# A change to a kernel

A Trainium2 kernel in raw Bass. Each change is traced through the code before it is run; then its result is given, and at the end why.

## The inputs

From the reference program:

~~~python
kernel_name = 'mk_flamingo_gated_d2_seqx_r4_f86d08'
~~~

The reference program's inputs, by name, type and shape:

~~~text
x: float32 [16, 100, 256]
ctx_768: float32 [16, 361, 192]
g_xattn: float32 [2]
g_ffn: float32 [2]
L0_xattn_Wq: float32 [256, 256]
L0_xattn_bq: float32 [256]
L0_xattn_Wk: float32 [192, 256]
L0_xattn_bk: float32 [256]
L0_xattn_Wv: float32 [192, 256]
L0_xattn_bv: float32 [256]
L0_xattn_W1: float32 [256, 512]
L0_xattn_b1: float32 [512]
L0_xattn_W2: float32 [512, 256]
L0_xattn_b2: float32 [256]
L0_ffn_Wq: float32 [256, 512]
L0_ffn_bq: float32 [512]
L0_ffn_bn_gamma: float32 [64]
L0_ffn_bn_beta: float32 [64]
L0_ffn_sub_key0: float32 [32, 32]
L0_ffn_sub_key1: float32 [32, 32]
L0_ffn_expert_down: float32 [256, 256]
L0_ffn_expert_up: float32 [256, 256]
L1_xattn_Wq: float32 [256, 512]
L1_xattn_Wk: float32 [192, 512]
L1_xattn_Wv: float32 [192, 512]
L1_xattn_Wo: float32 [512, 256]
L1_xattn_bo: float32 [256]
L1_ffn_w1: float32 [8, 256, 1024]
L1_ffn_w2: float32 [8, 1024, 256]
~~~

## The kernel

This version passes the check below. Parts that the changes do not touch are left out, as marked.

~~~python
from contextlib import ExitStack
import concourse.bass as bass
from concourse import mybir
F32 = mybir.dt.float32
BF16 = mybir.dt.bfloat16
F32R = mybir.dt.float32r
ALU = mybir.AluOpType
ACT = mybir.ActivationFunctionType
AX = mybir.AxisListType
B, S, D = 16, 100, 256
M, DC = 361, 192
DT = DC - 128
# ... lines 13 to 15 left out
H1, D1 = 8, 64
HID = 512
MSTART = [0, 128, M - 128]
OVERLAP = 2 * 128 - MSTART[2]
TOP, NKEY, NEXP = 4, 32, 256
WK = B * 4
EPS = 1e-5
TINY = 1e-24
def program(nc, x, ctxT, g_xattn, g_ffn, Wq0, bq0, Wk0, bk0, Wv0, bv0, W1, b1, W2, b2, Wqf, bqf, gamma, beta,
            key0, key1, downT, up, Wq1, Wk1, Wv1, Wo1, bo1, w1T, w2, out):
    with ExitStack() as stack:
# ... lines 27 to 31 left out
        def bank(n, *dims, parts=128, dt=F32):
            size = 1
            for d in dims:
                size *= d
            ap = psum[0:parts, n, 0:size] if dt == F32 else psum[0:parts, n, :].bitcast(dt)[:, 0:size]
            if len(dims) == 1:
                return ap
            names = " ".join("abc"[:len(dims)])
            return ap.rearrange(f"p ({names}) -> p {names}", **{n: d for n, d in zip("abc", dims)})
# ... lines 41 to 48 left out
        ident = sb("ident", [128, 128]); identb = sb("identb", [128, 128], BF16)
# ... lines 50 to 59 left out
        xs = sb("xs", [S, B, D])
        hidden = sb("hidden", [S, B, NEXP])
        qall = sb("qall", [128, 4, B * S])
        qstat = sb("qstat", [128, 4, B, 6])
        prod = sb("prod", [128, 2, D])
# ... lines 65 to 67 left out
        xl = sb("xl", [S, 2, D]); xT = sb("xT", [128, 2, S]); xT2 = sb("xT2", [128, 2, S])
        mx = sb("mx", [S, H0]); parts = sb("parts", [S, 2, 96], BF16); mxb = sb("mxb", [96, 2, 8, S], BF16)
        prob = sb("prob", [128, 2, 3, 4, S])
# ... lines 71 to 82 left out
        v0 = sb1("v0", [128, 3, H0, 32])
# ... lines 84 to 101 left out
        def need(eng, s, value):
            if not isinstance(value, int) or value > 0:
                eng.wait_ge(s, value)
# ... lines 105 to 140 left out
        def load_context(eng, b, done):
            eng.dma_start(ctx[:, 0, 0:M], ctxT[b, 0:128, :]).then_inc(done, 16)
            for i in range(2):
                eng.dma_start(ctx[64 * i:64 * i + 64, 1, 0:M], ctxT[b, 128:DC, :]).then_inc(done, 16)
        wstage = qall[:].rearrange("p c n -> p (c n)")[:, 0:2 * 1536].rearrange("p (k n) -> p k n", k=2)
        with nc.Block() as block:
            @block.sync
            def _(sp):
                sp.dma_start(xs[:], x.rearrange("b s d -> s b d")).then_inc(x_loaded, 16)
# ... lines 150 to 189 left out
                def next_context(b):
                    sp.wait_ge(ctx_lo, b)
                    sp.wait_ge(ctx_mix, b)
                    load_context(sp, b, ctx_loaded)
# ... lines 194 to 209 left out
            def _(pool):
# ... lines 211 to 214 left out
                nc.gpsimd.memset(ctx[:, :, M:MP], 0.0).then_inc(padded, 1)
# ... lines 216 to 237 left out
                for i in range(2):
                    nc.gpsimd.tensor_tensor(quads[:, i, :], quads[:, i, :], quads[:, i + 2, :], ALU.add).then_inc(halves, 1)
                pool.wait_ge(halves, 2)
                nc.gpsimd.tensor_tensor(pairmask[:], quads[:, 0, :], quads[:, 1, :], ALU.add).then_inc(halves, 1)
# ... lines 242 to 247 left out
                nc.gpsimd.tensor_scalar(gb2[:], b2b[:], tgate[0:S, 0:1], None, ALU.mult).then_inc(consts_ready, 1)
                nc.gpsimd.tensor_scalar(gbo[:], bo1b[:], tgate[0:S, 1:2], None, ALU.mult).then_inc(consts_ready, 1)
                nc.gpsimd.tensor_scalar(bv0m[:], bv0b[:], lastmask[:], None, ALU.mult).then_inc(consts_ready, 1)
                pool.wait_ge(consts_ready, 6)
                def root1(b):
                    pool.wait_ge(ln1_var, b + 1)
                    nc.gpsimd.tensor_tensor(vare[:, 0, :], mv[:, 0, 1:2], eps[:], ALU.add).then_inc(ln1_eps, 1)
                    pool.wait_ge(ln1_eps, b + 1)
                    nc.gpsimd.tensor_tensor(rstd[:, 0, :], vare[:, 0, :], half[0:S, :], ALU.pow).then_inc(ln1_rstd, 1)
                def bias_residual(b):
                    pool.wait_ge(xl1_ready, b + 1)
                    nc.gpsimd.tensor_tensor(xs[:, b, :], xs[:, b, :], gb2[:], ALU.add).then_inc(biased, 1)
                def mask_queries(b):
                    bk, n = ring("q", b - 1)
                    pool.wait_ge(ring_free[bk], n + 1)
                    nc.gpsimd.tensor_tensor(
                        qm[:], qT[:].unsqueeze(2).broadcast_to([128, 2, 2, S]),
                        pairmask[:].unsqueeze(1).unsqueeze(3).broadcast_to([128, 2, 2, S]), ALU.mult).then_inc(q_masked, 1)
                    pool.wait_ge(q_hi, b + 1)
                    nc.gpsimd.tensor_tensor(qlo[:], qm[:], qhi[:].bitcast(F32), ALU.subtract).then_inc(q_lo, 1)
                def step(b, p, attn, after, more):
# ... lines 269 to 271 left out
                    if after:
                        t = b - 1
                        pool.wait_ge(ln2_var, t + 1)
                        nc.gpsimd.tensor_tensor(vare[:, 1, :], mv[:, 1, 1:2], eps[:], ALU.add).then_inc(ln2_eps, 1)
# ... lines 276 to 286 left out
            def _(act):
                act.wait_ge(loaded, NLOADED)
                nc.scalar.activation(tgate[:], gate[:], ACT.Tanh).then_inc(gates_ready, 1)
# ... lines 290 to 293 left out
                def drain_tail(name, b, dst, src, func=ACT.Copy):
# ... lines 295 to 300 left out
                def drain_xT(b):
                    bk, n = ring("xT", b - 1)
                    act.wait_ge(ring_full[bk], n + 1)
                    nc.scalar.activation(xT[:], bank(bk, 2, S), ACT.Copy).then_inc(ring_free[bk], 1)
# ... lines 305 to 307 left out
                def step(b, p, attn, after, more):
                    t = b - 1
                    if after:
                        drain_tail("oT", t, oT[:, 0:2, :], bank(7, 2, S))
# ... lines 312 to 319 left out
                    if after:
                        drain_tail("x2T", t, xT2[:], bank(7, 2, S))
# ... lines 322 to 324 left out
                    if after:
                        drain_tail("down", t, hidden[:, t, :], bank(7, NEXP, parts=S))
                    if attn:
                        for i in range(12):
                            sb_, n = stb(f"t{i}", b)
                            act.wait_ge(st_full[sb_], n + 1)
                            nc.scalar.activation(prob[:, i // 3 % 2, i % 3, :, :], bank(4 + sb_, 4, S), ACT.Exp,
                                                 scale=D0 ** -0.5).then_inc(st_free[sb_], 1)
# ... lines 333 to 335 left out
                        nc.scalar.activation(oTp[:], bank(6, 4, S), ACT.Copy).then_inc(o_free, 1)
# ... lines 337 to 343 left out
            def _(dve):
# ... lines 345 to 355 left out
                def norm(b, k, stat_sem, var_sem, rstd_sem, ready):
                    carry()
                    nc.vector.bn_stats(stat[:, k, :], xs[:, b, :]).then_inc(stat_sem, 1)
                    dve.wait_ge(stat_sem, b + 1)
                    carry()
                    nc.vector.bn_aggr(mv[:, k, :], stat[:, k, :]).then_inc(var_sem, 1)
                def norm_apply(b, k, rstd_sem, ready):
                    dve.wait_ge(rstd_sem, b + 1)
                    nc.vector.tensor_scalar(xl[:, k, :], xs[:, b, :], mv[:, k, 0:1], rstd[:, k, :], ALU.subtract,
                                            ALU.mult).then_inc(ready, 1)
                def key_remainder(b, c):
                    bk, n = ring(f"k{c}", b - 1)
                    dve.wait_ge(k_hi, 2 * b + c + 1)
                    nc.vector.scalar_tensor_tensor(klo[:, c, :], bank(bk, MP), bk0s[:, c:c + 1], khi[:, c, :].bitcast(F32),
                                                   ALU.add, ALU.subtract).then_inc(ring_free[bk], 1)
                def bias_queries(b):
                    bk, n = ring("q", b - 1)
                    dve.wait_ge(ring_full[bk], n + 1)
                    nc.vector.tensor_tensor(qT[:], bank(bk, 2, S), bq0s[:].unsqueeze(2).broadcast_to([128, 2, S]),
                                            ALU.add).then_inc(ring_free[bk], 1)
                def step(b, p, attn, after, more):
                    t = b - 1
                    def drain_values(mc):
# ... lines 379 to 381 left out
                        if mc < 2:
                            nc.vector.tensor_tensor(v0[:, mc, :, 0:D0], src, bv0b[:].rearrange("p (h d) -> p h d", h=H0),
                                                    ALU.add).then_inc(ring_free[bk], 1)
                        else:
                            nc.vector.scalar_tensor_tensor(v0[:, mc, :, 0:D0], src, lastmask[:],
                                                           bv0m[:].rearrange("p (h d) -> p h d", h=H0), ALU.mult,
                                                           ALU.add).then_inc(ring_free[bk], 1)
                    def maxima(i):
                        bk, n = ring(f"s{i}", b)
                        dve.wait_ge(ring_full[bk], n + 1)
                        nc.vector.reduce_max(mx[:, i:i + 1], bank(bk, M, parts=S), AX.X).then_inc(ring_free[bk], 1)
                    def split(c):
# ... lines 394 to 396 left out
                        nc.vector.tensor_copy(parts[:, c, 0:8], mx[:, 8 * c:8 * c + 8]).then_inc(parts_hi, 1)
# ... lines 398 to 400 left out
                    def spread(c):
                        dve.wait_ge(tail_full, tail(f"m{c}", t) + 1)
                        nc.vector.tensor_tensor(mxb[:, c, :, :],
                                                bank(7, S, parts=96, dt=BF16).unsqueeze(1).broadcast_to([96, 8, S]),
                                                partmask[:].unsqueeze(2).broadcast_to([96, 8, S]), ALU.mult).then_inc(tail_free, 1)
                    if attn:
                        drain_values(0)
                    if after:
# ... lines 409 to 412 left out
                        nc.vector.tensor_tensor(o[:, 0:D].rearrange("p (h d) -> p h d", h=H0), nat[:, :, 0:D0],
                                                rden[:].unsqueeze(2).broadcast_to([S, H0, D0]), ALU.mult).then_inc(tail_free, 1)
# ... lines 415 to 419 left out
                    if after:
                        dve.wait_ge(tail_full, tail("h", t) + 1)
                        nc.vector.tensor_tensor(h[:], bank(7, HID, parts=S), b1b[:], ALU.add).then_inc(tail_free, 1)
# ... lines 423 to 425 left out
                    if attn:
                        bk, n = ring("prod", b)
                        dve.wait_ge(ring_full[bk], n + 1)
                        if isinstance(b, int) and b == 0:
                            nc.vector.tensor_copy(prod[:], bank(bk, 2, D)).then_inc(ring_free[bk], 1)
                        else:
                            nc.vector.tensor_tensor(prod[:], bank(bk, 2, D), prod[:], ALU.add).then_inc(ring_free[bk], 1)
# ... lines 433 to 435 left out
                    if after:
                        dve.wait_ge(tail_full, tail("y", t) + 1)
                        dve.wait_ge(biased, t + 1)
                        nc.vector.scalar_tensor_tensor(xs[:, t, :], bank(7, D, parts=S), tgate[0:S, 0:1], xs[:, t, :],
                                                       ALU.mult, ALU.add).then_inc(tail_free, 1)
# ... lines 441 to 459 left out
                    if after:
                        dve.wait_ge(tail_full, tail("qf", t) + 1)
                        nc.vector.tensor_tensor(qall[:, :, bass.ts(t, S)], bank(7, 4, S), bqfs[:].unsqueeze(2).broadcast_to([128, 4, S]),
                                                ALU.add).then_inc(tail_free, 1)
# ... lines 464 to 486 left out
            def _(pe):
# ... lines 488 to 520 left out
                def step(b, p, attn, after, more):
# ... lines 522 to 524 left out
                    def scores(*heads):
                        for i in heads:
                            bk, n = ring(f"s{i}", b)
                            need(pe, ring_free[bk], n)
                            c, hd = divmod(i, 8)
                            nc.tensor.matmul(bank(bk, MP, parts=S), qstack[:, p, c, hd // 2, hd % 2, :], kstack[:, p, c, hd // 2, :],
                                             start=True, stop=True).then_inc(ring_full[bk], 1)
                    def put_parts(c):
                        open_tail(f"m{c}")
                        pe.wait_ge(parts_ready, 2 * b + c + 1)
                        nc.tensor.transpose(bank(7, S, parts=96, dt=BF16), parts[:, c, :], identb[0:S, 0:S]).then_inc(tail_full, 1)
                    def tscores(i):
                        g, mc = divmod(i, 3)
                        c = g // 2
                        hs = slice(4 * (g % 2), 4 * (g % 2) + 4)
                        if mc == 0 and g % 2 == 0:
                            pe.wait_ge(tail_free, tail(f"m{c}", t) + 1)
                        k, n = stb(f"t{i}", b)
                        need(pe, st_free[k], n)
                        dst = bank(4 + k, 4 * S)
                        nc.tensor.matmul(dst, negones[:], mxb[:, c, hs, :].rearrange("p h s -> p (h s)"), start=True, stop=False)
                        for a in range(2):
                            q = 2 * (g % 2) + a
                            last = nc.tensor.matmul(dst[:, 2 * S * a:2 * S * a + 2 * S], kstack[:, p, c, q, chunk[mc]],
                                                    qstack[:, p, c, q, :, :].rearrange("p a s -> p (a s)"), start=False, stop=a == 1)
                        last.then_inc(st_full[k], 1)
                    def values(i):
                        g, mc = divmod(i, 3)
# ... lines 553 to 561 left out
                    def values_of(mc):
                        project(f"v{mc}", b, lambda k: bank(k, D), [(cparts[:, x, chunk[mc]], wctx[:, w, VAL0]) for w, x in PASSES])
# ... lines 564 to 626 left out
                    if after:
                        open_tail("qf")
                        for mo in range(4):
                            for k in range(2):
                                last = nc.tensor.matmul(bank(7, 4, S)[:, mo, :], wqf[:, k, 128 * mo:128 * mo + 128], xT2[:, k, :],
                                                        start=k == 0, stop=k == 1)
                        last.then_inc(tail_full, 1)
                    if attn:
                        scores(10, 11)
                    if more:
                        transpose_x(b + 1)
                    if after:
                        open_tail("down")
                        for k in range(2):
                            last = nc.tensor.matmul(bank(7, NEXP, parts=S), xT2[:, k, :], downs[:, k, :], start=k == 0, stop=k == 1)
                        last.then_inc(tail_full, 1)
                    if attn:
                        scores(12)
                    if more:
                        queries(b + 1)
                    if attn:
                        put_parts(0)
                        scores(13, 14, 15)
                        for mc in range(3):
                            bk, n = ring(f"v{mc}", b)
                            pe.wait_ge(ring_free[bk], n + 1)
                        for i in range(12):
                            if i == 4:
                                put_parts(1)
                            tscores(i)
# ... lines 657 to 670 left out
        ups = sb("ups", [128, 2, D]); wq1 = sb("wq1", [128, 2, HID]); wo1 = sb("wo1", [128, 4, D])
# ... lines 672 to 675 left out
        with nc.Block() as block:
            @block.sync
            def _(sp):
                for w, src in ((ups, up), (wq1, Wq1), (wo1, Wo1)):
# ... lines 680 to 682 left out
            def _(act):
                nc.scalar.activation(hidden[:], hidden[:], ACT.Gelu).then_inc(gelu_done, 1)
                act.wait_ge(gelu_done, 1)
            @block.tensor
            def _(pe):
# ... lines 688 to 692 left out
                nc.tensor.transpose(bank(2, 128), keyd[:], ident[:]).then_inc(keyT_full, 1)
            @block.gpsimd
            def _(pool):
# ... lines 696 to 698 left out
                nc.gpsimd.tensor_scalar(varq[:], varq[:], EPS, None, ALU.add).then_inc(rstdq_eps, 1)
# ... lines 700 to 702 left out
            def _(dve):
# ... lines 704 to 712 left out
                then(nc.vector.reduce_sum(mean[:], bank(0, 4), AX.X))
                then(nc.vector.tensor_scalar(dev[:], agg[:, :, 0], mean[:], None, ALU.subtract))
                then(nc.vector.tensor_tensor(dev[:], dev[:], dev[:], ALU.mult))
                then(nc.vector.tensor_tensor(spreads[:], dev[:], agg[:, :, 1], ALU.add))
                then(nc.vector.tensor_tensor(keysq[:], keys[:], keys[:], ALU.mult))
                then(nc.vector.reduce_sum(keyn[:], keysq[:], AX.X))
                nc.vector.tensor_scalar(keyn[:], keyn[:], TINY, None, ALU.max).then_inc(keyn_ready, 1)
                then(nc.vector.memset(keyd[:], 0.0))
                dve.wait_ge(spread_summed, 1)
                nc.vector.reduce_sum(varq[:], bank(1, 4), AX.X).then_inc(varq_ready, 1)
                dve.wait_ge(keyr_ready, 1)
                for i in range(4):
                    q = slice(32 * i, 32 * i + 32)
                    nc.vector.tensor_scalar(keyd[q, q], keys[q, :], keyr[q, :], None, ALU.mult).then_inc(keyd_ready, 1)
                dve.wait_ge(rstdq_ready, 1)
                then(nc.vector.tensor_tensor(qscale[:], rstdq[:], gam[:], ALU.mult))
                then(nc.vector.tensor_tensor(mean[:], mean[:], qscale[:], ALU.mult))
# ... lines 730 to 732 left out
        kT1 = sb("kT1", [128, 4, M]); v1 = sb("v1", [128, 3, H1, D1 + 1]); qz1 = sb("qz1", [128, 4, 2, S])
        rden1 = sb("rden1", [S, H1])
        qn = sb("qn", [128, 4, S]); qsq = sb("qsq", [128, 4, S]); n2s = sb("n2s", [S, 16]); rn = sb("rn", [S, 16])
# ... lines 736 to 738 left out
        prb = sb("prb", [S, 8, 2, NKEY]); outer = sb("outer", [S, 8, NEXP]); wt = sb("wt", [S, NEXP]); beyond = sb("beyond", [S, 1])
        gw = sb("gw", [S, NEXP]); gT = sb("gT", [128, 2, S])
        ctx3_loaded = sem("ctx3_loaded"); ctx3_hi = sem("ctx3_hi"); ctx3_lo = sem("ctx3_lo"); ctx3_mix = sem("ctx3_mix")
        masks_ready = sem("masks_ready"); v1_ones = sem("v1_ones"); stored = sem("stored")
        a_full = [sem(f"a_full{i}") for i in range(2)]
        a_free = [sem(f"a_free{i}") for i in range(2)]
        t_full = [sem(f"t_full{i}") for i in range(2)]
        t_free = [sem(f"t_free{i}") for i in range(2)]
        pv_full = [sem(f"pv_full{i}") for i in range(2)]
        pv_free = [sem(f"pv_free{i}") for i in range(2)]
        f_full = sem("f_full"); f_free = sem("f_free"); r_full = sem("r_full"); r_free = sem("r_free")
        ln3_stat = sem("ln3_stat"); ln3_var = sem("ln3_var"); ln3_eps = sem("ln3_eps"); ln3_rstd = sem("ln3_rstd"); xl3_ready = sem("xl3_ready")
        ln4_stat = sem("ln4_stat"); ln4_var = sem("ln4_var"); ln4_eps = sem("ln4_eps"); ln4_rstd = sem("ln4_rstd"); xl4_ready = sem("xl4_ready")
        hi3 = sem("parts_hi3"); parts3 = sem("parts_ready3"); biased3 = sem("biased3"); rden1_ready = sem("rden1_ready")
        qn_ready = sem("qn_ready"); qsq_ready = sem("qsq_ready"); rn_ready = sem("rn_ready"); expo_ready = sem("expo_ready")
# ... lines 754 to 771 stand in the diff
            step(0, True, False, True, True)
            with eng.Fori(1, B - 2) as b:
                step(b, True, True, True, True)
            step(B - 2, True, True, True, False)
            step(B - 1, True, True, False, False)
            step(B, False, True, False, False)
        with nc.Block() as block:
            @block.sync
            def _(sp):
                def store(t):
                    sp.wait_ge(r_free, r3("out", t) + 1)
                    sp.dma_start(out[t], xs[:, t, :]).then_inc(stored, 16)
                load_context(sp, 0, ctx3_loaded)
                with sp.Fori(1, B) as b:
                    sp.wait_ge(ctx3_lo, b)
                    sp.wait_ge(ctx3_mix, b)
                    load_context(sp, b, ctx3_loaded)
                    store(b - 1)
                store(B - 1)
                sp.wait_ge(stored, 16 * B)
            @block.gpsimd
            def _(pool):
                nc.gpsimd.memset(score[:], FILL).then_inc(masks_ready, 1)
                nc.gpsimd.memset(v1[:], 1.0).then_inc(v1_ones, 1)
                pool.wait_ge(v1_ones, 1)
                nc.gpsimd.affine_select(out=v1[:, 2, :, :].rearrange("p h d -> p (h d)"), in_=v1[:, 2, :, :].rearrange("p h d -> p (h d)"),
                                        compare_op=ALU.is_ge, fill=0.0, base=-OVERLAP, pattern=[[0, H1 * (D1 + 1)]],
                                        channel_multiplier=1).then_inc(masks_ready, 1)
                def root(b, k, var, eps_added, ready):
                    pool.wait_ge(var, b + 1)
                    nc.gpsimd.tensor_tensor(vare[:, k, :], mv[:, k, 1:2], eps[:], ALU.add).then_inc(eps_added, 1)
                    pool.wait_ge(eps_added, b + 1)
# ... lines 804 to 817 stand in the diff
                        root(m, 0, ln3_var, ln3_eps, ln3_rstd)
                    if mix:
                        split_lo(pool, b + 1, ctx3_hi, ctx3_lo)
                    if choose:
                        pool.wait_ge(outer_ready, f + 1)
                        nc.gpsimd.tensor_tensor(outer[:, 0:4, :], outer[:, 0:4, :], outer[:, 4:8, :], ALU.add).then_inc(halved, 1)
                        pool.wait_ge(halved, 2 * f + 1)
                        nc.gpsimd.tensor_tensor(outer[:, 0:2, :], outer[:, 0:2, :], outer[:, 2:4, :], ALU.add).then_inc(halved, 1)
                        pool.wait_ge(halved, 2 * f + 2)
                        nc.gpsimd.tensor_tensor(wt[:], outer[:, 0, :], outer[:, 1, :], ALU.add).then_inc(wt_ready, 1)
                steps(pool, step)
            @block.scalar
            def _(act):
                def drain(name, b, dst, src, func=ACT.Copy, **kw):
                    k, n = a3(name, b)
                    act.wait_ge(a_full[k], n + 1)
                    nc.scalar.activation(dst, src(k), func, **kw).then_inc(a_free[k], 1)
                def step(b, attn, after, mix, choose):
                    t, m, f = b - 1, b + 1, b + 2
                    if choose:
# ... lines 838 to 878 stand in the diff
                def carry():
                    nc.vector.memset(scratch[:], 0.0)
                dve.wait_ge(masks_ready, 2)
                def norm(b, k, stat_sem, var_sem):
                    carry()
                    nc.vector.bn_stats(stat[:, k, :], xs[:, b, :]).then_inc(stat_sem, 1)
                    dve.wait_ge(stat_sem, b + 1)
                    carry()
                    nc.vector.bn_aggr(mv[:, k, :], stat[:, k, :]).then_inc(var_sem, 1)
                def norm_apply(b, k, rstd_sem, ready):
                    dve.wait_ge(rstd_sem, b + 1)
                    nc.vector.tensor_scalar(xl[:, k, :], xs[:, b, :], mv[:, k, 0:1], rstd[:, k, :], ALU.subtract,
                                            ALU.mult).then_inc(ready, 1)
                def step(b, attn, after, mix, choose):
                    t, m, f = b - 1, b + 1, b + 2
                    if after:
                        for i in range(2):
                            dve.wait_ge(pv_full[i], t + 1)
                            src = bank(4 + i, 4, D1 + 1, parts=S)
                            nc.vector.reciprocal(rden1[:, 4 * i:4 * i + 4], src[:, :, D1]).then_inc(rden1_ready, 1)
                            dve.wait_ge(rden1_ready, 2 * t + i + 1)
                            nc.vector.tensor_tensor(o[:, D * i:D * i + D].rearrange("p (h d) -> p h d", h=4), src[:, :, 0:D1],
                                                    rden1[:, 4 * i:4 * i + 4].unsqueeze(2).broadcast_to([S, 4, D1]),
                                                    ALU.mult).then_inc(pv_free[i], 1)
                    if attn:
                        k, n = a3("q", b)
                        dve.wait_ge(a_full[k], n + 1)
# ... lines 906 to 911 stand in the diff
                        nc.vector.scalar_tensor_tensor(xs[:, t, :], bank(7, D, parts=S), tgate[0:S, 1:2], xs[:, t, :], ALU.mult,
# ... lines 913 to 944 stand in the diff
                        split_mix(dve, b + 1, ctx3_hi, ctx3_mix)
                    if choose:
                        dve.wait_ge(f_full, f3("sc", b) + 1)
                        dve.wait_ge(rn_ready, f + 1)
                        nc.vector.tensor_tensor(score[:, :, 0:NKEY], bank(6, 16, NKEY, parts=S), rn[:].unsqueeze(2).broadcast_to([S, 16, NKEY]),
                                                ALU.mult).then_inc(f_free, 1)
                        dve.wait_ge(f_free, f3("sc", b) + 1)
# ... lines 952 to 962 left out
                        nc.vector.scalar_tensor_tensor(kept[:], marked[:, :, 0:NKEY], TAKEN / 2, expo[:], ALU.is_ge,
                                                       ALU.mult).then_inc(kept_ready, 1)
                        dve.wait_ge(kept_ready, f + 1)
                        nc.vector.reduce_sum(den[:], kept[:], AX.X).then_inc(den_ready, 1)
                        dve.wait_ge(den_ready, f + 1)
                        nc.vector.reciprocal(rdn[:], den[:]).then_inc(rdn_ready, 1)
                        dve.wait_ge(rdn_ready, f + 1)
                        nc.vector.tensor_tensor(prb[:].rearrange("p h s k -> p (h s) k"), kept[:], rdn[:].unsqueeze(2).broadcast_to([S, 16, NKEY]),
                                                ALU.mult).then_inc(prb_ready, 1)
                        dve.wait_ge(prb_ready, f + 1)
                        nc.vector.tensor_tensor(outer[:].rearrange("p h (i j) -> p h i j", i=8),
# ... lines 974 to 986 stand in the diff
                def step(b, attn, after, mix, choose):
                    t, m, f = b - 1, b + 1, b + 2
                    def project(name, dst, pairs):
                        k, n = a3(name, b)
                        need(pe, a_free[k], n)
                        for j in range(len(pairs)):
                            last = nc.tensor.matmul(dst(k), pairs[j][0], pairs[j][1], start=j == 0, stop=j == len(pairs) - 1)
                        last.then_inc(a_full[k], 1)
                    def keys_of(c):
# ... lines 996 to 1004 stand in the diff
                                             stop=False)
                            for c in range(2):
                                last = nc.tensor.matmul(dst[:, 2 * S * c:2 * S * c + 2 * S], kT1[:, 2 * g + c, chunk[mc]],
                                                        qz1[:, 2 * g + c, :, :].rearrange("p h s -> p (h s)"), start=False, stop=c == 1)
                            last.then_inc(t_full[i % 2], 1)
                    def attend(g):
                        need(pe, pv_free[g], b)
                        for i in (3 * g + 1, 3 * g + 2):
                            pe.wait_ge(t_free[i % 2], 3 * b + i // 2 + 1)
                        for j in range(4):
                            for mc in range(3):
# ... lines 1016 to 1025 stand in the diff
                            pe.wait_ge(pv_free[i], t + 1)
                        for k in range(4):
# ... lines 1028 to 1069 stand in the diff
                        for c in range(4):
                            last = nc.tensor.matmul(bank(6, 4, 4, parts=S)[:, c, :], qsq[:, c, :], ones4[:], start=True, stop=True)
                        last.then_inc(f_full, 1)
                    if mix:
                        need(pe, f_free, f3("gT", b))
                        pe.wait_ge(gw_ready, m + 1)
                        for k in range(2):
# ... lines 1077 to 1109 stand in the diff
_INS = ["x", "ctxT", "g_xattn", "g_ffn", "L0_xattn_Wq", "L0_xattn_bq", "L0_xattn_Wk", "L0_xattn_bk", "L0_xattn_Wv", "L0_xattn_bv",
        "L0_xattn_W1", "L0_xattn_b1", "L0_xattn_W2", "L0_xattn_b2", "L0_ffn_Wq", "L0_ffn_bq", "L0_ffn_bn_gamma", "L0_ffn_bn_beta",
        "L0_ffn_sub_key0", "L0_ffn_sub_key1", "downT", "L0_ffn_expert_up", "L1_xattn_Wq", "L1_xattn_Wk", "L1_xattn_Wv",
        "L1_xattn_Wo", "L1_xattn_bo", "w1T", "w2"]
def kernel(**inputs):
    import numpy as _np
# ... lines 1116 to 1123 left out
    laid["w1T"] = laid["L1_ffn_w1"].transpose(0, 2, 1).reshape(B, 128, 4, D)
    laid["w2"] = laid["L1_ffn_w2"].reshape(B, 128, 4, D)
# ... lines 1126 to 1131 left out
    args.append(nc.dram_tensor("out_0", (B, S, D), _mybir.dt.float32, kind="ExternalOutput").ap())
# ... lines 1133 to 1135 left out
~~~

## The check

Each version is built for the chip and then run in the instruction-level simulator with its race detector on. The run must end, and the outputs must be finite and agree with the reference within bounds. A version can fail by a data race, a semaphore race, a deadlock, NaN or inf, wrong values, a read of memory that it has not written, or a refusal by the build. The simulator fills memory that was never written with NaN and refuses most reads of bytes that still belong to an earlier tile. The race detector takes semaphore waits and drains, with what follows from them, as order. Queue order serves between TensorE's matmuls and transposes, except in the row-tile case below; on another engine it does not order a compute instruction's write after an earlier compute instruction's read, whatever the distance. It also counts as data races, when nothing orders them, two engines on one PSUM bank and 32-partition quadrant, reads included; two matmuls from different row tiles of one tiling mode into one bank and quadrant; and two Pool instructions in which different Q7 cores both read or both write the same 16 partitions, the cores being counted from each operand's start partition. A wait on an engine's compute instruction covers its earlier compute instructions. Most reads of SBUF or PSUM bytes last written under another tensor's name are refused, padding included.

## Change 1, to the kernel above

~~~diff
--- before.py
+++ after.py
@@ -754,18 +754,18 @@
         top_ready = sem("top_ready"); floor_set = sem("floor_set"); marked_ready = sem("marked_ready"); kept_ready = sem("kept_ready")
         den_ready = sem("den_ready"); rdn_ready = sem("rdn_ready"); prb_ready = sem("prb_ready"); outer_ready = sem("outer_ready")
         halved = sem("halved"); wt_ready = sem("wt_ready"); beyond_ready = sem("beyond_ready"); wt_whole = sem("wt_whole"); gw_ready = sem("gw_ready")
-        A3 = {n: i for i, n in enumerate(["k0", "k1", "q", "k2", "k3", "v0", "v1"] + [f"s{i}" for i in range(H1)] + ["v2"])}
-        R3 = {n: i for i, n in enumerate(["m", "oT", "y", "x4T", "out"])}
+        A3 = {n: i for i, n in enumerate(["k0", "k1", "q", "k2", "k3", "v0", "v1", "v2"] + [f"s{i}" for i in range(H1)])}
+        R3 = ["oT", "y", "x4T", "out", "m"]
+        F3 = ["n2", "gT", "y2", "sc", "x3T"]
         def a3(name, b):
             return A3[name] % 2, b * (len(A3) // 2) + A3[name] // 2
         def f3(name, b):
             if not isinstance(b, int):
-                return 6 + 5 * b + ["x3T", "n2", "gT", "sc", "y2"].index(name)
-            uses = [(s, n) for s in range(-2, B) for n, on in
-                    (("x3T", s >= 0), ("n2", s < B - 2), ("gT", -1 <= s < B - 1), ("sc", s < B - 2), ("y2", -1 <= s < B - 1)) if on]
+                return 7 + 5 * b + F3.index(name)
+            uses = [(s, n) for s in range(-2, B) for n in F3 if (s < B - 2 if n in ("n2", "sc") else -1 <= s < B - 1)]
             return uses.index((b, name))
-        def r3(name, b):
-            return b * len(R3) + R3[name]
+        def r3(name, t):
+            return 1 + t * len(R3) + R3.index(name)
         def steps(eng, step):
             step(-2, False, False, False, True)
             step(-1, False, False, True, True)
@@ -804,14 +804,15 @@
                     nc.gpsimd.tensor_tensor(rstd[:, k, :], vare[:, k, :], half[0:S, :], ALU.pow).then_inc(ready, 1)
                 def step(b, attn, after, mix, choose):
                     t, m, f = b - 1, b + 1, b + 2
-                    if attn:
-                        pool.wait_ge(xl3_ready, b + 1)
-                        nc.gpsimd.tensor_tensor(xs[:, b, :], xs[:, b, :], gbo[:], ALU.add).then_inc(biased3, 1)
-                    if after:
-                        root(t, 1, ln4_var, ln4_eps, ln4_rstd)
                     if choose:
                         pool.wait_ge(qn_ready, f + 1)
                         nc.gpsimd.tensor_tensor(qsq[:], qn[:], qn[:], ALU.mult).then_inc(qsq_ready, 1)
+                    if attn:
+                        pool.wait_ge(xl3_ready, b + 1)
+                        nc.gpsimd.tensor_tensor(xs[:, b, :], xs[:, b, :], gbo[:], ALU.add).then_inc(biased3, 1)
+                    if after:
+                        root(t, 1, ln4_var, ln4_eps, ln4_rstd)
+                    if choose:
                         pool.wait_ge(f_free, f3("n2", b) + 1)
                         nc.gpsimd.tensor_tensor(rn[:], n2s[:], half[0:S, :].broadcast_to([S, 16]), ALU.pow).then_inc(rn_ready, 1)
                     if mix:
@@ -838,41 +839,44 @@
                         nc.scalar.activation(qn[:], qall[:, :, bass.ts(f, S)], ACT.Identity, scale=qscale[:],
                                              bias=qshift[:]).then_inc(qn_ready, 1)
                     if attn:
-                        drain("k0", b, kT1[:, 0, :], lambda k: bank(k, M))
+                        for c in range(2):
+                            drain(f"k{c}", b, kT1[:, c, :], lambda k: bank(k, M))
                     if after:
                         act.wait_ge(r_full, r3("oT", t) + 1)
                         nc.scalar.activation(oT[:], bank(7, 4, S), ACT.Copy).then_inc(r_free, 1)
                     if attn:
-                        act.wait_ge(f_full, f3("x3T", b) + 1)
-                        nc.scalar.activation(xT[:], bank(6, 2, S), ACT.Copy).then_inc(f_free, 1)
-                        for c in range(1, 4):
+                        for c in range(2, 4):
                             drain(f"k{c}", b, kT1[:, c, :], lambda k: bank(k, M))
-                    if after:
-                        act.wait_ge(r_full, r3("x4T", t) + 1)
-                        nc.scalar.activation(xT2[:], bank(7, 2, S), ACT.Copy).then_inc(r_free, 1)
-                    if attn:
                         act.wait_ge(masks_ready, 2)
                         for mc in range(2):
                             drain(f"v{mc}", b, v1[:, mc, :, 0:D1], lambda k: bank(k, H1, D1), ACT.Identity)
                     if mix:
                         act.wait_ge(f_full, f3("gT", b) + 1)
                         nc.scalar.activation(gT[:], bank(6, 2, S), ACT.Copy).then_inc(f_free, 1)
-                    def probabilities(g):
-                        for mc in range(3):
-                            i = 3 * g + mc
-                            act.wait_ge(t_full[i % 2], 3 * b + i // 2 + 1)
-                            nc.scalar.activation(prob[:, g, mc, :, :], bank(2 + i % 2, 4, S), ACT.Exp,
-                                                 scale=D1 ** -0.5).then_inc(t_free[i % 2], 1)
                     if attn:
                         drain("v2", b, v1[:, 2, :, 0:D1], lambda k: bank(k, H1, D1), ACT.Identity, scale=lastmask[:])
-                        probabilities(0)
                     if mix:
                         split_hi(act, b + 1, ctx3_loaded, ctx3_hi)
+                    if after:
+                        act.wait_ge(r_full, r3("x4T", t) + 1)
+                        nc.scalar.activation(xT2[:], bank(7, 2, S), ACT.Copy).then_inc(r_free, 1)
+                    def probabilities(*chunks):
+                        for i in chunks:
+                            act.wait_ge(t_full[i % 2], 3 * b + i // 2 + 1)
+                            nc.scalar.activation(prob[:, i // 3, i % 3, :, :], bank(2 + i % 2, 4, S), ACT.Exp,
+                                                 scale=D1 ** -0.5).then_inc(t_free[i % 2], 1)
+                    if attn:
+                        probabilities(0, 1)
+                    if mix:
+                        act.wait_ge(f_full, f3("x3T", b) + 1)
+                        nc.scalar.activation(xT[:], bank(6, 2, S), ACT.Copy).then_inc(f_free, 1)
+                    if attn:
+                        probabilities(2)
                     if choose:
                         act.wait_ge(f_free, f3("sc", b) + 1)
                         nc.scalar.activation(expo[:], score[:, :, 0:NKEY], ACT.Exp).then_inc(expo_ready, 1)
                     if attn:
-                        probabilities(1)
+                        probabilities(3, 4, 5)
                 steps(act, step)
             @block.vector
             def _(dve):
@@ -906,6 +910,12 @@
                         nc.vector.tensor_tensor(qz1[:], bank(k, 4, S).unsqueeze(2).broadcast_to([128, 4, 2, S]),
                                                 headmask1[:].unsqueeze(1).unsqueeze(3).broadcast_to([128, 4, 2, S]),
                                                 ALU.mult).then_inc(a_free[k], 1)
+                    if mix:
+                        dve.wait_ge(beyond_ready, m + 1)
+                        dve.wait_ge(wt_ready, m + 1)
+                        nc.vector.tensor_tensor(wt[:, NEXP - 1:NEXP], wt[:, NEXP - 1:NEXP], beyond[:], ALU.add).then_inc(wt_whole, 1)
+                        dve.wait_ge(wt_whole, m + 1)
+                        nc.vector.tensor_tensor(gw[:], wt[:], hidden[:, m, :], ALU.mult).then_inc(gw_ready, 1)
                     if after:
                         dve.wait_ge(r_full, r3("y", t) + 1)
                         dve.wait_ge(biased3, t + 1)
@@ -913,32 +923,41 @@
                                                        ALU.add).then_inc(r_free, 1)
                         dve.wait_ge(r_free, r3("y", t) + 1)
                         norm(t, 1, ln4_stat, ln4_var)
+                    if choose:
+                        dve.wait_ge(f_full, f3("n2", b) + 1)
+                        nc.vector.tensor_scalar(n2s[:], bank(6, 16, parts=S), TINY, None, ALU.max).then_inc(f_free, 1)
+                    if after:
                         norm_apply(t, 1, ln4_rstd, xl4_ready)
+                    def maxima(*heads):
+                        for i in heads:
+                            k, n = a3(f"s{i}", b)
+                            dve.wait_ge(a_full[k], n + 1)
+                            nc.vector.reduce_max(mx[:, i:i + 1], bank(k, M, parts=S), AX.X).then_inc(a_free[k], 1)
+                    if attn:
+                        maxima(0, 1)
+                    if mix:
+                        dve.wait_ge(f_full, f3("y2", b) + 1)
+                        nc.vector.scalar_tensor_tensor(xs[:, m, :], bank(6, D, parts=S), tgate[0:S, 2:3], xs[:, m, :], ALU.mult,
+                                                       ALU.add).then_inc(f_free, 1)
+                        dve.wait_ge(f_free, f3("y2", b) + 1)
+                        norm(m, 0, ln3_stat, ln3_var)
+                    if attn:
+                        maxima(2, 3)
+                    if mix:
+                        norm_apply(m, 0, ln3_rstd, xl3_ready)
+                    if after:
                         dve.wait_ge(r_full, r3("out", t) + 1)
                         nc.vector.scalar_tensor_tensor(xs[:, t, :], bank(7, D, parts=S), tgate[0:S, 3:4], xs[:, t, :], ALU.mult,
                                                        ALU.add).then_inc(r_free, 1)
-                    if mix:
-                        dve.wait_ge(beyond_ready, m + 1)
-                        dve.wait_ge(wt_ready, m + 1)
-                        nc.vector.tensor_tensor(wt[:, NEXP - 1:NEXP], wt[:, NEXP - 1:NEXP], beyond[:], ALU.add).then_inc(wt_whole, 1)
-                        dve.wait_ge(wt_whole, m + 1)
-                        nc.vector.tensor_tensor(gw[:], wt[:], hidden[:, m, :], ALU.mult).then_inc(gw_ready, 1)
-                    if choose:
-                        dve.wait_ge(f_full, f3("n2", b) + 1)
-                        nc.vector.tensor_scalar(n2s[:], bank(6, 16, parts=S), TINY, None, ALU.max).then_inc(f_free, 1)
-                    if attn:
-                        for i in range(H1):
-                            k, n = a3(f"s{i}", b)
-                            dve.wait_ge(a_full[k], n + 1)
-                            nc.vector.reduce_max(mx[:, i:i + 1], bank(k, M, parts=S), AX.X).then_inc(a_free[k], 1)
+                    if attn:
+                        maxima(4, 5, 6, 7)
                         for i in (H1 - 2, H1 - 1):
                             k, n = a3(f"s{i}", b)
                             dve.wait_ge(a_free[k], n + 1)
                         nc.vector.tensor_copy(parts[:, 0, 0:8], mx[:, 0:8]).then_inc(hi3, 1)
                         dve.wait_ge(hi3, b + 1)
                         nc.vector.tensor_tensor(parts[:, 0, 32:40], mx[:, 0:8], parts[:, 0, 0:8], ALU.subtract).then_inc(parts3, 1)
-                    if attn:
-                        dve.wait_ge(r_full, r3("m", b) + 1)
+                        dve.wait_ge(r_full, r3("m", t) + 1)
                         nc.vector.tensor_tensor(mxb[:, 0, :, :], bank(7, S, parts=96, dt=BF16).unsqueeze(1).broadcast_to([96, 8, S]),
                                                 partmask[:].unsqueeze(2).broadcast_to([96, 8, S]), ALU.mult).then_inc(r_free, 1)
                     if mix:
@@ -974,13 +993,6 @@
                                                 prb[:, :, 0, 0:8].unsqueeze(3).broadcast_to([S, 8, 8, NKEY]),
                                                 prb[:, :, 1, :].unsqueeze(2).broadcast_to([S, 8, 8, NKEY]), ALU.mult).then_inc(outer_ready, 1)
                         nc.vector.reduce_sum(beyond[:], prb[:, :, 0, 8:NKEY], AX.XY).then_inc(beyond_ready, 1)
-                    if mix:
-                        dve.wait_ge(f_full, f3("y2", b) + 1)
-                        nc.vector.scalar_tensor_tensor(xs[:, m, :], bank(6, D, parts=S), tgate[0:S, 2:3], xs[:, m, :], ALU.mult,
-                                                       ALU.add).then_inc(f_free, 1)
-                        dve.wait_ge(f_free, f3("y2", b) + 1)
-                        norm(m, 0, ln3_stat, ln3_var)
-                        norm_apply(m, 0, ln3_rstd, xl3_ready)
                 steps(dve, step)
             @block.tensor
             def _(pe):
@@ -996,9 +1008,9 @@
                         project(f"k{c}", lambda k: bank(k, MP), [(wctx[:, w, KEY1.start + 128 * c:KEY1.start + 128 * c + 128], cparts[:, x, :]) for w, x in PASSES])
                     def values_of(mc):
                         project(f"v{mc}", lambda k: bank(k, HID), [(cparts[:, x, chunk[mc]], wctx[:, w, VAL1]) for w, x in PASSES])
-                    def probabilities(g):
-                        for mc in range(3):
-                            i = 3 * g + mc
+                    def tscores(*chunks):
+                        for i in chunks:
+                            g, mc = divmod(i, 3)
                             need(pe, t_free[i % 2], 3 * b + i // 2)
                             dst = bank(2 + i % 2, 4 * S)
                             nc.tensor.matmul(dst, negones[:], mxb[:, 0, 4 * g:4 * g + 4, :].rearrange("p h s -> p (h s)"), start=True,
@@ -1016,10 +1028,17 @@
                                 last = nc.tensor.matmul(bank(4 + g, 4, D1 + 1, parts=S)[:, j, :], prob[:, g, mc, j, :],
                                                         v1[:, mc, 4 * g + j, :], start=mc == 0, stop=mc == 2)
                         last.then_inc(pv_full[g], 1)
+                    def scores(*heads):
+                        for i in heads:
+                            k, n = a3(f"s{i}", b)
+                            need(pe, a_free[k], n)
+                            nc.tensor.matmul(bank(k, M, parts=S), qz1[:, i // 2, i % 2, :], kT1[:, i // 2, :], start=True,
+                                             stop=True).then_inc(a_full[k], 1)
                     if attn:
                         pe.wait_ge(ctx3_lo, b + 1)
                         pe.wait_ge(ctx3_mix, b + 1)
                         keys_of(0)
+                        keys_of(1)
                     if after:
                         need(pe, r_free, r3("oT", t))
                         for i in range(2):
@@ -1028,42 +1047,24 @@
                             last = nc.tensor.transpose(bank(7, 4, S)[:, k, :], o[:, 128 * k:128 * k + 128], ident[0:S, 0:S])
                         last.then_inc(r_full, 1)
                     if attn:
-                        pe.wait_ge(xl3_ready, b + 1)
-                        need(pe, f_free, f3("x3T", b))
-                        for k in range(2):
-                            last = nc.tensor.transpose(bank(6, 2, S)[:, k, :], xl[:, 0, 128 * k:128 * k + 128], ident[0:S, 0:S])
-                        last.then_inc(f_full, 1)
-                        keys_of(1)
                         k, n = a3("q", b)
                         need(pe, a_free[k], n)
-                        pe.wait_ge(f_free, f3("x3T", b) + 1)
+                        pe.wait_ge(f_free, f3("x3T", b - 1) + 1)
                         for mo in range(4):
                             for j in range(2):
                                 last = nc.tensor.matmul(bank(k, 4, S)[:, mo, :], wq1[:, j, 128 * mo:128 * mo + 128], xT[:, j, :],
                                                         start=j == 0, stop=j == 1)
                         last.then_inc(a_full[k], 1)
+                        keys_of(2)
+                        keys_of(3)
                     if after:
                         need(pe, r_free, r3("y", t))
                         for k in range(4):
                             last = nc.tensor.matmul(bank(7, D, parts=S), oT[:, k, :], wo1[:, k, :], start=k == 0, stop=k == 3)
                         last.then_inc(r_full, 1)
                     if attn:
-                        keys_of(2)
-                        keys_of(3)
-                    if after:
-                        need(pe, r_free, r3("x4T", t))
-                        pe.wait_ge(xl4_ready, t + 1)
-                        for k in range(2):
-                            last = nc.tensor.transpose(bank(7, 2, S)[:, k, :], xl[:, 1, 128 * k:128 * k + 128], ident[0:S, 0:S])
-                        last.then_inc(r_full, 1)
-                    if attn:
                         values_of(0)
                         values_of(1)
-                    if after:
-                        need(pe, r_free, r3("out", t))
-                        for k in range(2):
-                            last = nc.tensor.matmul(bank(7, D, parts=S), xT2[:, k, :], prod[:, k, :], start=k == 0, stop=k == 1)
-                        last.then_inc(r_full, 1)
                     if choose:
                         need(pe, f_free, f3("n2", b))
                         pe.wait_ge(qsq_ready, f + 1)
@@ -1077,33 +1078,51 @@
                             last = nc.tensor.transpose(bank(6, 2, S)[:, k, :], gw[:, 128 * k:128 * k + 128], ident[0:S, 0:S])
                         last.then_inc(f_full, 1)
                     if attn:
-                        k, n = a3("k3", b)
-                        pe.wait_ge(a_free[k], n + 1)
-                        for i in range(H1):
-                            k, n = a3(f"s{i}", b)
-                            need(pe, a_free[k], n)
-                            nc.tensor.matmul(bank(k, M, parts=S), qz1[:, i // 2, i % 2, :], kT1[:, i // 2, :], start=True,
-                                             stop=True).then_inc(a_full[k], 1)
+                        values_of(2)
+                    if after:
+                        need(pe, r_free, r3("x4T", t))
+                        pe.wait_ge(xl4_ready, t + 1)
+                        for k in range(2):
+                            last = nc.tensor.transpose(bank(7, 2, S)[:, k, :], xl[:, 1, 128 * k:128 * k + 128], ident[0:S, 0:S])
+                        last.then_inc(r_full, 1)
+                    if attn:
+                        for name in ("v0", "v1"):
+                            k, n = a3(name, b)
+                            pe.wait_ge(a_free[k], n + 1)
+                        scores(0, 1)
+                    if mix:
+                        need(pe, f_free, f3("y2", b))
+                        for k in range(2):
+                            last = nc.tensor.matmul(bank(6, D, parts=S), gT[:, k, :], ups[:, k, :], start=k == 0, stop=k == 1)
+                        last.then_inc(f_full, 1)
+                    if attn:
+                        scores(2, 3)
+                    if after:
+                        need(pe, r_free, r3("out", t))
+                        for k in range(2):
+                            last = nc.tensor.matmul(bank(7, D, parts=S), xT2[:, k, :], prod[:, k, :], start=k == 0, stop=k == 1)
+                        last.then_inc(r_full, 1)
+                    if attn:
+                        scores(4, 5, 6, 7)
                     if choose:
                         need(pe, f_free, f3("sc", b))
                         for c in range(4):
                             last = nc.tensor.matmul(bank(6, 4, 128, parts=S)[:, c, :], qn[:, c, :], keyT[:], start=True, stop=True)
                         last.then_inc(f_full, 1)
                     if attn:
-                        need(pe, r_free, r3("m", b))
+                        need(pe, r_free, r3("m", t))
                         pe.wait_ge(parts3, b + 1)
                         nc.tensor.transpose(bank(7, S, parts=96, dt=BF16), parts[:, 0, :], identb[0:S, 0:S]).then_inc(r_full, 1)
-                        values_of(2)
-                    if attn:
-                        pe.wait_ge(r_free, r3("m", b) + 1)
-                        probabilities(0)
+                        pe.wait_ge(r_free, r3("m", t) + 1)
+                        tscores(0, 1)
                     if mix:
-                        need(pe, f_free, f3("y2", b))
+                        pe.wait_ge(xl3_ready, m + 1)
+                        need(pe, f_free, f3("x3T", b))
                         for k in range(2):
-                            last = nc.tensor.matmul(bank(6, D, parts=S), gT[:, k, :], ups[:, k, :], start=k == 0, stop=k == 1)
+                            last = nc.tensor.transpose(bank(6, 2, S)[:, k, :], xl[:, 0, 128 * k:128 * k + 128], ident[0:S, 0:S])
                         last.then_inc(f_full, 1)
                     if attn:
-                        probabilities(1)
+                        tscores(2, 3, 4, 5)
                         attend(0)
                         attend(1)
                 steps(pe, step)
~~~

### Trace

1. The diff, hunk by hunk.
- 754: `A3` puts v2 before s0..s7. `R3` becomes the list oT, y, x4T, out, m, and `r3` becomes `1 + t * len(R3) + R3.index(name)`. `F3` becomes n2, gT, y2, sc, x3T.
- 804 (Pool): the `qsq` product goes ahead of `biased3` and `root(t, 1)`.
- 838 (ACT): k0 and k1 are drained together. The drain of x3T into `xT` goes late, under `mix`. The v2 drain and `split_hi` now come ahead of the x4T drain into `xT2`. `probabilities` takes chunk numbers.
- 906, 913, 974 (DVE): `gw` goes earlier, n2 goes between `norm` and `norm_apply`, the maxima are divided, y2 and the ln3 norm go among them, and "out" goes after `maxima(2, 3)`.
- 996, 1016, 1028, 1077 (PE): the order of uses of banks 0/1 (`a_*`), 6 (`f_*`) and 2/3 (`t_*`) is changed to match.
- The sync block with `load_context` and `store` is outside every hunk.

2. Does the `a3` numbering match the issue order? Sixteen names give 8 uses per bank and step. PE issues k0, k1, q, k2, k3, v0, v1, v2, s0..s7, alternating banks 0, 1, 0, 1 and so on. For v1: bank 0, n = 8b+3. For s0: bank 0, n = 8b+4. The wait for v1 asks `a_free[0]` ≥ 8b+4, equal to what s0 needs. The numbers agree.

3. Is `kT1` complete before `scores(0, 1)`? PE waits for the releases of v0 and v1. ACT drains k0, k1, k2, k3 ahead of v0, and a wait on an engine's compute instruction covers its earlier compute instructions. `qz1` comes with q's release on bank 0, which precedes k3 and v1 there. Closed by `for name in ("v0", "v1")`.

4. Does `f3` count properly? Step -2 gives n2=0, sc=1. Step -1 gives n2=2, gT=3, y2=4, sc=5, x3T=6. Step 0 starts at 7, so `7 + 5 * b` holds. Step 14 has gT, y2, x3T = 77, 78, 79. PE's wait at q in step 0 is `f3("x3T", -1) + 1` = 7; in step 1 it is 12; in step 15 it is 80. PE issues n2, gT, y2, sc, x3T, the same order. Agreed.

5. Does `r3` count properly? In step 0, "m" has t = -1: 1-5+4 = 0. Step 1 has oT=1, y=2, x4T=3, out=4, m=5. Step 16 has 76..79. PE issues oT, y, x4T, out, m. Agreed.

6. Can x3T ahead of `expo` on ACT block? PE's x3T needs `f_free` past sc, which DVE's `score` product gives. That product waits for `f_full` and `rn_ready`, neither of which comes from `expo`. DVE reaches it after `split_mix`, which takes `ctx3_hi` from ACT's `split_hi`, earlier on ACT. No cycle in that pair by itself, provided `split_hi` runs.

7. Can `split_hi` run where it now stands? It writes for context b+1 and is given `ctx3_loaded`; its body is left out, but its argument is the load semaphore, and it reads the data that `load_context` places in `ctx`. Where `ctx3_loaded` for context b+1 comes from is printed on SP:
`load_context(sp, 0, ctx3_loaded)`, then per trip `sp.wait_ge(ctx3_lo, b)`, `sp.wait_ge(ctx3_mix, b)`, `load_context(sp, b, ctx3_loaded)`, `store(b - 1)`.
And `store(t)` begins `sp.wait_ge(r_free, r3("out", t) + 1)`. A wait holds the rest of SP's stream, so load(2) follows the wait for "out" of batch 0.

8. By hand.
- Step -1: ACT does `split_hi` for 0 from load(0). Pool and DVE finish lo and mix, so SP's first trip issues load(1), 48 more increments, then stands at `store(0)`, waiting for `r_free` ≥ r3("out", 0)+1 = 5.
- Step 0 has no `after`. ACT does `split_hi` for 1 from load(1). The DVE release of "m" brings `r_free` to 1.
- Step 1 (t = 0): ACT drains k0, k1, then oT, so `r_free` is 2. DVE's y gives 3. ACT continues with k2, k3, v0, v1, gT, v2, then meets `split_hi(act, b + 1, ctx3_loaded, ctx3_hi)` for context 2.
- Context 2 is loaded only in SP's second trip, which SP reaches after `store(0)`, which needs `r_free` = 5.

9. Can `r_free` reach 5 without ACT? The fourth release is ACT's own x4T drain: `act.wait_ge(r_full, r3("x4T", t) + 1)` and `nc.scalar.activation(xT2[:], ...).then_inc(r_free, 1)`, now after `split_hi`. The fifth is DVE's "out", which waits for `f`ull from PE's out matmul, and that matmul has `need(pe, r_free, r3("out", t))` = 4. Correction of a word: the DVE wait is `r_full`, not an f semaphore. So 3 stays 3.

10. The cycle is ACT `split_hi`(2) → SP load(2) → SP `store(0)` → DVE "out"(0) → PE out(0) → ACT x4T(0) → behind `split_hi`(2) on ACT. ACT's queue is strict FIFO, as the Trainium skill's TensorE page states. Before the change the x4T drain preceded v0 and `split_hi` came after the first probabilities, so "out" could finish first. Nothing in the hunks reorders `store` against the next load.

11. Could the hidden body of `split_hi` avoid the wait? It would then read context 2 unloaded, with nothing else on ACT ordering the DMA; a failure of another kind. The DMA's semaphore being handed in points to the wait.

12. Remaining places. `qn` is rewritten after `expo` waited for sc's release, so PE has read it. `qsq` is rewritten after `qn_ready`, which follows that. `split_hi` against PE's reads of `cparts`: the v2 drain stands before it and covers the last projection. `xl[:, 0]` is rewritten after PE's x3T of the step before, because PE's later y2 follows it. These hold.

13. Weighing: no earlier race was found in steps -2 to 0; the cycle of step 10 is met in step 1 on every schedule. The forecast is a hang at batch 1, with ACT standing at the context load and SP at the store.

Verdict before the run: it deadlocks (chance of passing: 3 in 100).

### Result

The version deadlocked.

~~~text
DeadlockException: Deadlock detected!
simulate(): machine quiescent with 18 timeline(s) still parked — deadlock:
  Core 0: ACT waits for SP, SP waits for ACT.
  The program has branches, so an instruction said to be still to come may never run.
  Core 0: ACT is stuck at I-2827 (Activation, kernel.py:132): ctx3_loaded (Sem167) is 96 and must be >= 144. SP I-2558 (DMACopy, kernel.py:142) adds 16 on each pass of its loop, and SP is stuck in that loop at I-4299; 2 more instructions would add to it.
  Core 0: SP is stuck at I-4299 (FusedRegOps, just before kernel.py:783): r_free (Sem189) is 3 and must be >= 5. ACT I-2796 (Activation, kernel.py:846) adds 1 on 
~~~

## Trying a fix

Steps 8 to 10 found this cycle: `ctx3_loaded` 96 of 144 is ACT awaiting load(2), and `r_free` 3 of 5 is SP in `store(0)`; the message is cut after ACT's increment. Loads must precede the store that needs ACT; moving SP's stores keeps ACT's new order.

~~~diff
--- before.py
+++ after.py
@@ -783,9 +783,13 @@
                     sp.dma_start(out[t], xs[:, t, :]).then_inc(stored, 16)
                 load_context(sp, 0, ctx3_loaded)
-                with sp.Fori(1, B) as b:
+                sp.wait_ge(ctx3_lo, 1)
+                sp.wait_ge(ctx3_mix, 1)
+                load_context(sp, 1, ctx3_loaded)
+                with sp.Fori(2, B) as b:
                     sp.wait_ge(ctx3_lo, b)
                     sp.wait_ge(ctx3_mix, b)
                     load_context(sp, b, ctx3_loaded)
-                    store(b - 1)
+                    store(b - 2)
+                store(B - 2)
                 store(B - 1)
                 sp.wait_ge(stored, 16 * B)
~~~

Load(2) now waits only for `ctx3_lo` and `ctx3_mix` at 2, reached in step 0, so ACT passes `split_hi` and drains x4T. Later, load(b+1) follows `store(b - 2)`, whose output belongs to step b-1. All 16 batches are still stored once and loaded once, behind the same waits. The risks are the earlier overwrite of `ctx`, which those two waits should cover, and a race in steps 1 to 16 that the hang hid; neither shows in the printed code. Chance of passing: 88 in 100.

The patched version passed the check.

The pass confirms that the stores held the cycle; the patched version was not run on a chip. It cures the fault and keeps ACT's new order. Batch t's output is now issued behind load t+2, except at the end. "Loads must precede the store" is too strong: moving the x4T drain ahead of `split_hi` would also break the cycle, though that was not run. No other printed loop puts `store` between context loads. That `ctx3_lo` and `ctx3_mix` reach 2 in step 0, and that they cover the overwrite of `ctx`, rests on left-out split bodies; the pass is consistent with both.

## Why change 1 failed

SP's stream and ACT's queue run in order, so a wait at the head also holds the later instructions that would release the other side. This comes from the code and the message. In the passing kernel the x4T drain preceded `split_hi`, so the same SP loop could finish its store first. A chip would hang too: the Trainium skill's page "Debugging Trainium Hangs" names unsatisfiable semaphore waits as a cause.

The trace in hindsight. Steps 7 to 10 decided it, and they hold. The slip in step 9, "`f`ull", is corrected within that step to `r_full`.

Steps 7 and 11 rested on the left-out body of `split_hi`, inferred from its `ctx3_loaded` argument. The message settles that: ACT is stuck on that semaphore. Step 1 is wrong on banks 2/3: their chunks keep the order 0 to 5, and only the bank 6 work placed between them changes. Step 12's claim on `cparts` leans on unseen split bodies; the patched version ran through every step without a race reported.

To carry over. When a drain is moved behind a wait for loaded data on one engine, check whether the engine that issues the load first waits, in its own stream, for a count that cannot be reached without that drain, directly or through other engines; run the first trip that has both by hand.
